# A change to a kernel

A Trainium2 kernel in raw Bass. Each change is traced through the code before it is run; then its result is given, and at the end why.

## The inputs

From the reference program:

~~~python
kernel_name = 'mk_adj_preln_d1_adj_r2_a94aad'
_drawn_inputs = setup_inputs
def setup_inputs(seed: int=0):
    np.random.seed(seed)
    _w = jnp.asarray
    def _rec_inputs():
        import jax
        import jax.numpy as jnp
        _gk = jax.random.key(seed)
        x = 7.22e-05 + 1 * jax.random.normal(jax.random.fold_in(_gk, 1), (8, 1024, 512), jnp.float32)
        _a = jax.random.bernoulli(jax.random.fold_in(_gk, 2), 0.015625, (8, 1024, 1024))
        _a = jnp.logical_or(_a, jnp.swapaxes(_a, -1, -2))
        _a = jnp.logical_or(_a, jnp.eye(1024, dtype=bool))
        _af = _a.astype(jnp.float32)
        _af = _af * jax.random.uniform(jax.random.fold_in(_gk, 3), (8, 1024, 1024), jnp.float32, 0.05, 4.42607)
        adj = _af
        return (x, adj)
    x, adj = _rec_inputs()
    def _L0_gnn_setup():
        import jax, jax.numpy as jnp
        import numpy as np
        NUM_HEADS = 16
        key = jax.random.key(seed)
        ks = jax.random.split(key, 7)
        B, N, D = (16, 256, 512)
        return {'x': jax.random.normal(ks[0], (B, N, D), dtype=jnp.float32), 'spatial_encoding': jax.random.normal(ks[1], (B, N, N), dtype=jnp.float32), 'edge_encoding': jax.random.normal(ks[2], (B, N, N), dtype=jnp.float32), 'Wq': jax.random.normal(ks[3], (D, D), dtype=jnp.float32) * D ** (-0.5), 'Wk': jax.random.normal(ks[4], (D, D), dtype=jnp.float32) * D ** (-0.5), 'Wv': jax.random.normal(ks[5], (D, D), dtype=jnp.float32) * D ** (-0.5), 'Wo': jax.random.normal(ks[6], (D, D), dtype=jnp.float32) * D ** (-0.5)}
    _L0_gnn_all = _L0_gnn_setup()
    _L0_gnn_in = {k: v for k, v in _L0_gnn_all.items() if k in ('Wq', 'Wk', 'Wv', 'Wo')}
    del _L0_gnn_all
    return {'x': x, 'adj': adj, 'L0_gnn_Wq': _L0_gnn_in['Wq'], 'L0_gnn_Wk': _L0_gnn_in['Wk'], 'L0_gnn_Wv': _L0_gnn_in['Wv'], 'L0_gnn_Wo': _L0_gnn_in['Wo']}
def setup_inputs(seed=0):
    import zlib
    import numpy as np
    out = dict(_drawn_inputs(seed))
    spreads = {}
    factors = {'L0_gnn_Wq': 3.331, 'L0_gnn_Wk': 3.282}
    for name, (base, spread) in spreads.items():
        noise = np.random.default_rng([zlib.crc32(name.encode()), seed]).standard_normal(out[name].shape)
        drawn = base * np.exp(spread * noise) if base else spread * noise
        out[name] = jnp.asarray(drawn.astype(out[name].dtype))
    for name, factor in factors.items():
        out[name] = (out[name] * factor).astype(out[name].dtype)
    return out
~~~

## The kernel

This version passes the check below.

~~~python
from contextlib import ExitStack
import numpy as np
import concourse.bass as bass
from concourse import mybir
ALU = mybir.AluOpType
ACT = mybir.ActivationFunctionType
AX = mybir.AxisListType
F32 = mybir.dt.float32
F32R = mybir.dt.float32r
I32 = mybir.dt.int32
P = 128
B, N, D, HEADS = 8, 1024, 512, 16
HD = D // HEADS
HPG = P // HD
G = HEADS // HPG
NT = N // P
MC = N // P
DC = D // P
HALF = N // 2
UPG = NT * HPG
U = G * UPG
PAIR = 2 * HPG
NP = U // PAIR
LEAF = 64
EPS = 1e-5
NEWTON = 3
RSQRT_BITS = float(0x5F3759DF)
QSCALE = float(D) ** -0.5 / 2.0
HI, LO = 0, 1
PRODUCTS = ((HI, HI), (HI, LO), (LO, HI))
PROJECT = ((1, "k", 0), (6, "k", 1), (15, "q", 0), (20, "q", 1),
           (23, "v", 0), (25, "vt", 0), (27, "v", 1), (29, "vt", 1))
SIDE = [(g * UPG + s, kind, g + 1, i) for g in range(G - 1) for s, kind, i in PROJECT]
LAST = (G - 1) * UPG
SIDE += [(LAST + 2 * t + 1, "ln", G, t) for t in range(NT)]
SIDE += [(LAST + s, kind, G, i) for s, kind, i in (
    (17, "k", 0), (18, "out", 0), (19, "out", 1), (22, "k", 1), (25, "out", 2), (26, "q", 0),
    (27, "out", 3), (30, "q", 1), (31, "out", 4))]
SIDE += [(U, kind, G, i) for kind, i in (
    ("v", 0), ("vt", 0), ("out", 5), ("v", 1), ("vt", 1), ("out", 6), ("out", 7))]
LEAD = 2
SIDE += [(PAIR * (n + 1), "r", 0, n) for n in range(NP)]
SIDE.sort(key=lambda s: (s[0], s[1] != "r"))
assert all(sum(s[0] == u for s in SIDE) <= 1 for u in range(U))
FIRST = [(0, "ln", 0, t) for t in range(NT)] + [(0, kind, 0, i) for _, kind, i in PROJECT]
SPLIT = ("k", "q", "ln")
N_SIDE, N_FIRST = len(SIDE), len(FIRST)
N_SPLIT = sum(s[1] in SPLIT for s in SIDE)
N_FIRST_SPLIT = sum(s[1] in SPLIT for s in FIRST)
STACKS = 4 * HPG
def at_slot(slot):
    for n, (at, kind, g, i) in enumerate(SIDE):
        if at == slot:
            yield n, sum(t[1] in SPLIT for t in SIDE[:n]), kind, g, i
def first_pieces():
    for n, (_, kind, g, i) in enumerate(FIRST):
        yield n, sum(t[1] in SPLIT for t in FIRST[:n]), kind, g, i
def number(kind, g, i):
    return next(n for n, s in enumerate(SIDE) if s[1:] == (kind, g, i))
def unit(u):
    g, s = divmod(u, UPG)
    return g, s // HPG, s % HPG
WEIGHTS = ("k", "q", "v")
def weight_load(kind, g):
    return len(WEIGHTS) * g + WEIGHTS.index(kind)
def adj_attention_block(nc, x, adj, wq, wk, wv, wo, y):
    with ExitStack() as ctx:
        def sb(name, shape, dt=F32):
            return ctx.enter_context(nc.sbuf_tensor(name, shape, dt))
        def sem(name):
            return ctx.enter_context(nc.semaphore(name))
        w_split = nc.dram_tensor("w_split", [3, G, P, 2 * DC * P], F32, kind="Internal").ap()
        o_split = nc.dram_tensor("o_split", [2, G, P, N], F32, kind="Internal").ap()
        ident = sb("ident", [P, P])
        hT = [sb("hT_hi", [P, DC, N], F32R), sb("hT_lo", [P, DC, N], F32R)]
        w_proj = sb("w_proj", [P, 2, 2, DC, P], F32R)
        w_out = sb("w_out", [P, 2, DC, D], F32R)
        qf = sb("qf", [P, 2, HALF], F32R)
        kf = sb("kf", [P, 2, HALF], F32R)
        vTh = sb("vTh", [P, HALF])
        q_stack = sb("q_stack", [P, HPG, N], F32R)
        k_stack = sb("k_stack", [P, 2, HPG, N], F32R)
        v_sb = sb("v_sb", [P, 2, MC, P])
        adj_sb = sb("adj_sb", [P, 2, N])
        neg_a = sb("neg_a", [P, 2, N])
        prob = sb("prob", [P, 2, N])
        probT = sb("probT", [P, HPG, MC, 2 * P])
        x_ln = sb("x_ln", [P, 2, D])
        x_res = sb("x_res", [P, 2, D])
        o_norm = sb("o_norm", [P, 2 * P])
        recT = sb("recT", [P, 2 * P])
        o_hl = sb("o_hl", [P, 2, 2 * P], F32R)
        o_in = sb("o_in", [P, 2, 2, G, P], F32R)
        tree = sb("tree", [P, 512 + 256 + 128])
        leaf = sb("leaf", [P, 2, PAIR, LEAF])
        neg_max = sb("neg_max", [P, 2, PAIR])
        neg_sum = sb("neg_sum", [P, PAIR])
        nonzero = sb("nonzero", [P, PAIR])
        rec_sum = sb("rec_sum", [P, PAIR])
        rec = sb("rec", [P, PAIR])
        row_sum = sb("row_sum", [P, 2, PAIR])
        rec_rep = sb("rec_rep", [P, 2, HPG, HD])
        bn = sb("bn", [P, 6])
        mean_var = sb("mean_var", [P, 2])
        var_eps, rstd, newton = sb("var_eps", [P, 1]), sb("rstd", [P, 1]), sb("newton", [P, 1])
        ps = ctx.enter_context(nc.psum_tensor("ps", [P, 8, HALF], F32))
        side = ps[:, 7, :]
        heads_out = ps[:, 6, 0:2 * P]
        s_apart = sem("waits_carried_apart")
        s_zero, s_ident = sem("ident_zeroed"), sem("ident_ready")
        s_wload = [sem(f"weights_loaded_{i}") for i in range(4)]
        s_wt, s_whi, s_wlo = sem("weights_turned"), sem("weights_hi"), sem("weights_lo")
        s_wst = sem("weights_stored")
        s_adj = [sem("adj_loaded_0"), sem("adj_loaded_1")]
        s_x = [sem("x_ln_loaded_0"), sem("x_ln_loaded_1")]
        s_xr = [sem("x_res_loaded_0"), sem("x_res_loaded_1")]
        s_wp = [sem("w_proj_loaded_0"), sem("w_proj_loaded_1")]
        s_oin = [sem("o_in_loaded_0"), sem("o_in_loaded_1")]
        s_kst = sem("k_stacked")
        s_qst = [sem("q_stacked_0"), sem("q_stacked_1")]
        s_qk, s_max, s_exp = sem("scores_ready"), sem("max_ready"), sem("probs_ready")
        s_tree1, s_leaf = sem("scores_read_by_gpsimd"), sem("leaf_ready")
        s_tree = sem("tree_step")
        s_turn = sem("probs_turned")
        s_copy = [sem("first_half_copied"), sem("second_half_copied")]
        s_rr, s_rstep = sem("rec_rep_ready"), sem("rec_step")
        s_pv = sem("heads_ready")
        s_norm, s_ohi, s_olo = sem("o_norm_ready"), sem("o_hi_ready"), sem("o_lo_ready")
        s_ost = sem("o_stored")
        s_piece, s_hi, s_evac = sem("piece_ready"), sem("piece_hi"), sem("piece_evacuated")
        s_bn, s_mv, s_ve, s_guess = sem("bn_ready"), sem("mean_var_ready"), sem("var_eps_ready"), sem("rstd_guessed")
        s_newton, s_xn = sem("newton_step"), sem("xn_ready")
        s_y = [sem("y_stored_0"), sem("y_stored_1")]
        w_dram = (wk, wq, wv, wo)
        w_stage = [hT[0][:].rearrange("p c (h e) -> p (c h) e", h=2), hT[1][:].rearrange("p c (h e) -> p (c h) e", h=2),
                   k_stack[:, 0].rearrange("p c (h e) -> p (c h) e", h=2), w_out[:].rearrange("p s c e -> p (s c) e")]
        w_raw = probT[:].rearrange("p h c n -> p (h c n)").rearrange("p (w o d) -> p w o d", w=4, o=DC)
        block = ctx.enter_context(nc.Block())
        def pieces_before(b):
            return 0 if b is None else N_FIRST + b * N_SIDE
        def splits_before(b):
            return 0 if b is None else N_FIRST_SPLIT + b * N_SPLIT
        def groups_before(b):
            return 0 if b is None else b * G
        def norms_before(b):
            return 0 if b is None else NT + b * NT
        def apart(eng):
            eng.sem_inc(s_apart, 1)
        @block.sync
        def _(sp):
            def load_weights(load):
                g, which = divmod(load, len(WEIGHTS))
                sp.dma_start(w_proj[:, load % 2].rearrange("p s c e -> p (s c e)").bitcast(F32),
                             w_split[which, g % G]).then_inc(s_wp[load % 2], 16)
            def stack(kind, g, half):
                cols = slice(half * HALF, (half + 1) * HALF)
                for h in range(HPG):
                    dims = slice(h * HD, (h + 1) * HD)
                    for r in range(4):
                        rows = slice(r * HD, (r + 1) * HD)
                        if kind == "k":
                            sp.dma_start(k_stack[rows, g % 2, h, cols].bitcast(F32),
                                         kf[dims, r % 2, :].bitcast(F32)).then_inc(s_kst, 16)
                        else:
                            sp.dma_start(q_stack[rows, h, cols].bitcast(F32),
                                         qf[dims, r // 2, :].bitcast(F32)).then_inc(s_qst[half], 16)
            def load_x(b, t):
                sp.dma_start(x_ln[:, t % 2, :], x[b, t * P:(t + 1) * P, :]).then_inc(s_x[t % 2], 16)
            def load_adj(b, t):
                sp.dma_start(adj_sb[:, t % 2, :], adj[b, t * P:(t + 1) * P, :]).then_inc(s_adj[t % 2], 16)
            def store_heads(b, n):
                cols = slice((n % 4) * 2 * P, (n % 4 + 1) * 2 * P)
                sp.wait_ge(s_ohi, b * NP + n + 1)
                apart(sp)
                sp.wait_ge(s_olo, b * NP + n + 1)
                apart(sp)
                sp.dma_start(o_split[:, n // 4, :, cols].rearrange("s p n -> p s n"),
                             o_hl[:].bitcast(F32)).then_inc(s_ost, 16)
            def load_out_inputs(b, t):
                rows = slice(t * P, (t + 1) * P)
                if t >= 2:
                    sp.wait_ge(s_y[t % 2], 16 * (b * (NT // 2) + t // 2))
                    apart(sp)
                sp.dma_start(x_res[:, t % 2, :], x[b, rows, :]).then_inc(s_xr[t % 2], 16)
                sp.wait_ge(s_ost, 16 * (b * NP + (G - 1) * 4 + t // 2 + 1))
                apart(sp)
                for part in (HI, LO):
                    sp.dma_start(o_in[:, t % 2, part].bitcast(F32), o_split[part, :, :, rows].rearrange("g p n -> p g n")
                                 ).then_inc(s_oin[t % 2], 16)
            def after_piece(b, xb, n, kind, g, i):
                done = pieces_before(b) + n + 1
                if kind == "ln" and i + 2 < NT:
                    sp.wait_ge(s_piece, done)
                    apart(sp)
                    load_x(xb, i + 2)
                if kind == "k" or (kind == "q" and (i == 0 or b is None)):
                    if b is not None and kind == "q":
                        sp.wait_ge(s_qk, b * U + (g - 1) * UPG + UPG // 2)
                        apart(sp)
                    sp.wait_ge(s_evac, done)
                    apart(sp)
                    stack(kind, g, i)
                if kind in WEIGHTS and i == 1:
                    sp.wait_ge(s_piece, done)
                    apart(sp)
                    load_weights(weight_load(kind, g) + 2)
                if kind == "out":
                    sp.wait_ge(s_evac, done)
                    apart(sp)
                    sp.dma_start(y[b, i * P:(i + 1) * P, :], x_res[:, i % 2, :]).then_inc(s_y[i % 2], 16)
            for i, w in enumerate(w_dram):
                sp.dma_start(w_raw[:, i], w.rearrange("(o p) d -> p o d", p=P)).then_inc(s_wload[i], 16)
            load_x(0, 0)
            load_x(0, 1)
            load_adj(0, 0)
            for i in range(len(WEIGHTS)):
                sp.wait_ge(s_whi, DC * (i + 1))
                sp.wait_ge(s_wlo, DC * (i + 1))
                for g in range(G):
                    sp.dma_start(w_split[i, g].rearrange("p (s e) -> p s e", e=P),
                                 w_stage[i][:, :, g * P:(g + 1) * P].bitcast(F32)).then_inc(s_wst, 16)
            sp.wait_ge(s_wst, 16 * len(WEIGHTS) * G)
            load_weights(0)
            load_weights(1)
            for n, _, kind, g, i in first_pieces():
                after_piece(None, 0, n, kind, g, i)
            with sp.Fori(0, B) as b:
                nb = (b + 1) % B
                for u in range(U):
                    g, s = divmod(u, UPG)
                    if s % HPG == 0:
                        t = u // HPG + 1
                        if u:
                            sp.wait_ge(s_max, b * U + u)
                            apart(sp)
                        load_adj(b if t < NT * G else nb, t % NT)
                    if u > 0:
                        for n, _, kind, pg, i in at_slot(u - 1):
                            after_piece(b, nb, n, kind, pg, i)
                    if s == UPG - 1:
                        sp.wait_ge(s_qk, b * U + (g + 1) * UPG)
                        apart(sp)
                        sp.wait_ge(s_evac, pieces_before(b) + number("q", g + 1, 1) + 1)
                        apart(sp)
                        stack("q", g + 1, 1)
                    if u >= PAIR + 3 and (u - 3) % PAIR == 0:
                        store_heads(b, (u - 3) // PAIR - 1)
                    if u in (LAST - 4, LAST - 3):
                        load_x(nb, u - LAST + 4)
                    for t, at in ((0, 13), (1, 13), (2, 21), (3, 21), (4, 29), (5, 29)):
                        if u == LAST + at:
                            load_out_inputs(b, t)
                for n, _, kind, pg, i in at_slot(U - 1):
                    after_piece(b, nb, n, kind, pg, i)
                store_heads(b, NP - 1)
                load_out_inputs(b, NT - 2)
                for n, _, kind, pg, i in at_slot(U):
                    after_piece(b, nb, n, kind, pg, i)
                    if kind == "out" and i == NT - 3:
                        load_out_inputs(b, NT - 1)
                for i in range(2):
                    sp.wait_ge(s_y[i], 16 * (b * (NT // 2) + NT // 2))
                    apart(sp)
            for i in range(2):
                sp.wait_ge(s_y[i], 16 * B * NT // 2)
                apart(sp)
                sp.wait_ge(s_wp[i], 16 * (B * G * len(WEIGHTS) // 2 + (3 if i == 0 else 2)))
                apart(sp)
            sp.wait_ge(s_adj[0], 16 * (B * G * NT // 2 + 1))
            apart(sp)
        @block.gpsimd
        def _(pool):
            def rstd_of(k):
                pool.wait_ge(s_guess, k + 1)
                for step in range(NEWTON):
                    done = (k * NEWTON + step) * 4
                    pool.tensor_tensor(newton[:], rstd[:], rstd[:], ALU.mult).then_inc(s_newton, 1)
                    pool.wait_ge(s_newton, done + 1)
                    pool.tensor_tensor(newton[:], newton[:], var_eps[:], ALU.mult).then_inc(s_newton, 1)
                    pool.wait_ge(s_newton, done + 2)
                    apart(pool)
                    pool.tensor_scalar(newton[:], newton[:], -0.5, 1.5, ALU.mult, ALU.add).then_inc(s_newton, 1)
                    pool.wait_ge(s_newton, done + 3)
                    pool.tensor_tensor(rstd[:], rstd[:], newton[:], ALU.mult).then_inc(s_newton, 1)
                    if step + 1 < NEWTON:
                        pool.wait_ge(s_newton, done + 4)
            pool.memset(ident[:], 0.0).then_inc(s_zero, 1)
            pool.wait_ge(s_zero, 1)
            pool.affine_select(out=ident[:], in_=ident[:], compare_op=ALU.not_equal, fill=1.0, base=0,
                               pattern=[[-1, P]], channel_multiplier=1).then_inc(s_ident, 1)
            for t in range(NT):
                rstd_of(t)
            with pool.Fori(0, B) as b:
                for u in range(U):
                    n = u // PAIR
                    done = b * U + u
                    pool.wait_ge(s_max, done + 1)
                    pool.tensor_tensor(tree[:, 0:512], neg_a[:, u % 2, 0:512], neg_a[:, u % 2, 512:1024],
                                       ALU.add).then_inc(s_tree1, 1)
                    pool.wait_ge(s_tree1, done + 1)
                    pool.tensor_tensor(tree[:, 512:768], tree[:, 0:256], tree[:, 256:512],
                                       ALU.add).then_inc(s_tree, 1)
                    pool.wait_ge(s_tree, done * 2 + 1)
                    pool.tensor_tensor(tree[:, 768:896], tree[:, 512:640], tree[:, 640:768],
                                       ALU.add).then_inc(s_tree, 1)
                    pool.wait_ge(s_tree, done * 2 + 2)
                    pool.tensor_tensor(leaf[:, n % 2, u % PAIR, :], tree[:, 768:832], tree[:, 832:896],
                                       ALU.add).then_inc(s_leaf, 1)
                    if u >= LAST and (u - LAST) % 2 == 0 and (u - LAST) // 2 < NT:
                        rstd_of(norms_before(b) + (u - LAST) // 2)
        @block.tensor
        def _(pe):
            def scores(b, u):
                g, t, h = unit(u)
                if u >= 2:
                    pe.wait_ge(s_max, b * U + u - 1)
                if u % UPG == 0:
                    pe.wait_ge(s_kst, 16 * 2 * STACKS * (b * G + g + 1))
                    pe.wait_ge(s_qst[0], 16 * STACKS * (b * G + g + 1))
                if u % UPG == UPG // 2:
                    pe.wait_ge(s_qst[1], 16 * STACKS * (b * G + g + 1))
                for half in range(2):
                    mm = pe.matmul(ps[:, 2 * (u % 2) + half, :], q_stack[:, h, t * P:(t + 1) * P],
                                   k_stack[:, g % 2, h, half * HALF:(half + 1) * HALF], start=True, stop=True)
                mm.then_inc(s_qk, 1)
            def turn_probs(b, u):
                pe.wait_ge(s_exp, b * U + u + 1)
                for half in range(2):
                    if u:
                        pe.wait_ge(s_copy[half], b * U + u)
                    for c in range(4):
                        mm = pe.transpose(ps[:, 4 + half, c * P:(c + 1) * P],
                                          prob[:, u % 2, (4 * half + c) * P:(4 * half + c + 1) * P], ident[:])
                    mm.then_inc(s_turn, 1)
            def times_v(b, n):
                g = n // 4
                if n:
                    pe.wait_ge(s_norm, b * NP + n)
                pe.wait_ge(s_copy[0], b * U + PAIR * (n + 1))
                pe.wait_ge(s_copy[1], b * U + PAIR * (n + 1))
                pe.wait_ge(s_evac, pieces_before(b) + (number("vt", g, 1) + 1 if g else 0))
                for c in range(MC):
                    for h in range(HPG):
                        mm = pe.matmul(ps[h * HD:(h + 1) * HD, 6, 0:2 * P], v_sb[:, g % 2, c, h * HD:(h + 1) * HD],
                                       probT[:, h, c, :], start=(c == 0), stop=(c == MC - 1))
                mm.then_inc(s_pv, 1)
            def piece(b, n, kind, g, i):
                if n or b is not None:
                    pe.wait_ge(s_evac, pieces_before(b) + n)
                if kind in WEIGHTS:
                    load = weight_load(kind, g)
                    if i == 0:
                        loads = 0 if b is None else b * (G * len(WEIGHTS) // 2)
                        pe.wait_ge(s_wp[load % 2], 16 * (loads + load // 2 + 1))
                    for k, (c, (pw, ph)) in enumerate((c, p) for c in range(DC) for p in PRODUCTS):
                        mm = pe.matmul(side, w_proj[:, load % 2, pw, c, :], hT[ph][:, c, i * HALF:(i + 1) * HALF],
                                       start=(k == 0), stop=(k == DC * len(PRODUCTS) - 1))
                elif kind == "vt":
                    for c in range(4):
                        mm = pe.transpose(side[:, c * P:(c + 1) * P], vTh[:, c * P:(c + 1) * P], ident[:])
                elif kind == "ln":
                    pe.wait_ge(s_xn, norms_before(b) + i + 1)
                    for c in range(DC):
                        mm = pe.transpose(side[:, c * P:(c + 1) * P], x_ln[:, i % 2, c * P:(c + 1) * P], ident[:])
                elif kind == "r":
                    pe.wait_ge(s_rr, b * NP + i + 1)
                    for j in range(2):
                        mm = pe.transpose(side[:, j * P:(j + 1) * P],
                                          rec_rep[:, j].rearrange("p h d -> p (h d)"), ident[:])
                else:
                    pe.wait_ge(s_oin[i % 2], 32 * (b * (NT // 2) + i // 2 + 1))
                    for k, (c, (po, pw)) in enumerate((c, p) for c in range(G) for p in PRODUCTS):
                        mm = pe.matmul(side, o_in[:, i % 2, po, c, :], w_out[:, pw, c, :],
                                       start=(k == 0), stop=(k == G * len(PRODUCTS) - 1))
                mm.then_inc(s_piece, 1)
            pe.wait_ge(s_ident, 1)
            for k in range(4 * DC):
                w, ic = divmod(k, DC)
                if ic == 0:
                    pe.wait_ge(s_wload[w], 16)
                if k >= 4:
                    pe.wait_ge(s_wlo, k - 3)
                for oc in range(DC):
                    mm = pe.transpose(ps[:, k % 4, oc * P:(oc + 1) * P],
                                      w_raw[:, w, oc, ic * P:(ic + 1) * P], ident[:])
                mm.then_inc(s_wt, 1)
            pe.wait_ge(s_wlo, 4 * DC)
            for n, _, kind, g, i in first_pieces():
                piece(None, n, kind, g, i)
            for u in range(LEAD):
                scores(0, u)
            with pe.Fori(0, B) as b:
                for u in range(U):
                    scores(b, u + LEAD)
                    turn_probs(b, u)
                    if u and u % PAIR == 0:
                        times_v(b, u // PAIR - 1)
                    for n, _, kind, g, i in at_slot(u):
                        piece(b, n, kind, g, i)
                times_v(b, NP - 1)
                for n, _, kind, g, i in at_slot(U):
                    piece(b, n, kind, g, i)
        @block.scalar
        def _(act):
            def probs(b, u):
                n = u // PAIR
                act.wait_ge(s_max, b * U + u + 1)
                if u >= 2:
                    act.wait_ge(s_turn, (b * U + u - 1) * 2)
                act.activation(prob[:, u % 2, :], neg_a[:, u % 2, :], ACT.Exp,
                               bias=neg_max[:, n % 2, u % PAIR:u % PAIR + 1], scale=-1.0,
                               accum_out=row_sum[:, n % 2, u % PAIR:u % PAIR + 1]).then_inc(s_exp, 1)
            def copy_turned(b, u):
                _, t, h = unit(u)
                act.wait_ge(s_turn, (b * U + u) * 2 + 1)
                if u >= PAIR:
                    act.wait_ge(s_pv, b * NP + u // PAIR)
                act.copy(probT[:, h, 0:4, (t % 2) * P:(t % 2 + 1) * P],
                         ps[:, 4, :].rearrange("p (c n) -> p c n", n=P)).then_inc(s_copy[0], 1)
            def split_hi(b, n, m, kind, g, i):
                if kind not in SPLIT:
                    return
                act.wait_ge(s_piece, pieces_before(b) + n + 1)
                if kind == "k":
                    if b is not None or i:
                        act.wait_ge(s_kst, 16 * STACKS * (groups_before(b) * 2 + 2 * g + i))
                    act.copy(kf[:, HI, :], side).then_inc(s_hi, 1)
                elif kind == "q":
                    if b is not None or i:
                        act.wait_ge(s_qst[1 - i], 16 * STACKS * (groups_before(b) + g + i))
                    act.mul(qf[:, HI, :], side, QSCALE).then_inc(s_hi, 1)
                else:
                    act.activation(hT[HI][:, :, i * P:(i + 1) * P], side.rearrange("p (c n) -> p c n", n=P),
                                   ACT.Relu).then_inc(s_hi, 1)
            def heads_hi(b, n):
                act.wait_ge(s_norm, b * NP + n + 1)
                if n:
                    act.wait_ge(s_ost, 16 * (b * NP + n))
                act.copy(o_hl[:, HI, :], o_norm[:]).then_inc(s_ohi, 1)
            for k in range(4 * DC):
                w, ic = divmod(k, DC)
                act.wait_ge(s_wt, k + 1)
                act.copy(w_stage[w][:, HI * DC + ic, :], ps[:, k % 4, :]).then_inc(s_whi, 1)
            act.wait_ge(s_wst, 16 * len(WEIGHTS) * G)
            for n, m, kind, g, i in first_pieces():
                split_hi(None, n, m, kind, g, i)
            probs(0, 0)
            with act.Fori(0, B) as b:
                for u in range(U):
                    probs(b, u + 1)
                    if u:
                        for n, m, kind, g, i in at_slot(u - 1):
                            split_hi(b, n, m, kind, g, i)
                    copy_turned(b, u)
                    if u > PAIR and u % PAIR == 1:
                        heads_hi(b, u // PAIR - 1)
                heads_hi(b, NP - 1)
                for n, m, kind, g, i in at_slot(U):
                    split_hi(b, n, m, kind, g, i)
        @block.vector
        def _(dve):
            def bias_and_max(b, u):
                _, t, _ = unit(u)
                n = u // PAIR
                tile = u // HPG
                dve.wait_ge(s_qk, b * U + u + 1)
                if u % HPG == 0:
                    dve.wait_ge(s_adj[tile % 2], 16 * (b * (G * NT // 2) + tile // 2 + 1))
                if u >= 2:
                    dve.wait_ge(s_exp, b * U + u - 1)
                    dve.wait_ge(s_tree1, b * U + u - 1)
                apart(dve)
                dve.tensor_tensor_reduce(
                    neg_a[:, u % 2, :], ps[:, 2 * (u % 2):2 * (u % 2) + 2, :].rearrange("p h m -> p (h m)"),
                    adj_sb[:, tile % 2, :], -2.0, 3.0e38, ALU.add, ALU.min,
                    neg_max[:, n % 2, u % PAIR:u % PAIR + 1]).then_inc(s_max, 1)
            def copy_turned(b, u):
                _, t, h = unit(u)
                dve.wait_ge(s_turn, (b * U + u) * 2 + 2)
                if u >= PAIR:
                    dve.wait_ge(s_pv, b * NP + u // PAIR)
                dve.tensor_copy(probT[:, h, 4:8, (t % 2) * P:(t % 2 + 1) * P],
                                ps[:, 5, :].rearrange("p (c n) -> p c n", n=P)).then_inc(s_copy[1], 1)
            def reciprocals(b, n):
                steps = (b * NP + n) * 5
                dve.wait_ge(s_leaf, b * U + PAIR * (n + 1))
                dve.wait_ge(s_exp, b * U + PAIR * (n + 1))
                dve.tensor_reduce(neg_sum[:], leaf[:, n % 2], AX.X, ALU.add).then_inc(s_rstep, 1)
                dve.reciprocal(rec_sum[:], row_sum[:, n % 2]).then_inc(s_rstep, 1)
                dve.tensor_scalar(nonzero[:], neg_max[:, n % 2], 0.0, None, ALU.not_equal).then_inc(s_rstep, 1)
                dve.wait_ge(s_rstep, steps + 3)
                dve.scalar_tensor_tensor(nonzero[:], neg_sum[:], 0.0, nonzero[:], ALU.not_equal, ALU.max
                                         ).then_inc(s_rstep, 1)
                dve.wait_ge(s_rstep, steps + 4)
                dve.tensor_tensor(rec[:], nonzero[:], rec_sum[:], ALU.mult).then_inc(s_rstep, 1)
                dve.wait_ge(s_rstep, steps + 5)
                dve.tensor_copy(rec_rep[:].rearrange("p j h d -> p (j h) d"),
                                rec[:].unsqueeze(2).to_broadcast([P, PAIR, HD])).then_inc(s_rr, 1)
            def tile_stats(b, t):
                k = norms_before(b) + t
                loads = (t // 2 + 1) if b is None else (b * (NT // 2) + NT // 2 + t // 2 + 1)
                dve.wait_ge(s_x[t % 2], 16 * loads)
                dve.bn_stats(bn[:], x_ln[:, t % 2, :]).then_inc(s_bn, 1)
                dve.wait_ge(s_bn, k + 1)
                apart(dve)
                dve.bn_aggr(mean_var[:], bn[:]).then_inc(s_mv, 1)
                dve.wait_ge(s_mv, k + 1)
                dve.tensor_scalar(var_eps[:], mean_var[:, 1:2], EPS, None, ALU.add).then_inc(s_ve, 1)
                dve.wait_ge(s_ve, k + 1)
                dve.tensor_scalar(rstd[:].bitcast(I32), var_eps[:].bitcast(I32), -0.5, RSQRT_BITS,
                                  ALU.mult, ALU.add).then_inc(s_guess, 1)
            def tile_norm(b, t):
                k = norms_before(b) + t
                dve.wait_ge(s_newton, (k + 1) * NEWTON * 4)
                dve.tensor_scalar(x_ln[:, t % 2, :], x_ln[:, t % 2, :], mean_var[:, 0:1], rstd[:, 0:1],
                                  ALU.subtract, ALU.mult).then_inc(s_xn, 1)
            def evacuate(b, n, m, kind, g, i):
                dve.wait_ge(s_piece, pieces_before(b) + n + 1)
                if kind in SPLIT:
                    dve.wait_ge(s_hi, splits_before(b) + m + 1)
                side_c = side.rearrange("p (c n) -> p c n", n=P)
                if kind == "k":
                    op = dve.scalar_tensor_tensor(kf[:, LO, :], side, 1.0, kf[:, HI, :].bitcast(F32),
                                                  ALU.mult, ALU.subtract)
                elif kind == "q":
                    op = dve.scalar_tensor_tensor(qf[:, LO, :], side, QSCALE, qf[:, HI, :].bitcast(F32),
                                                  ALU.mult, ALU.subtract)
                elif kind == "ln":
                    rows = slice(i * P, (i + 1) * P)
                    op = dve.scalar_tensor_tensor(hT[LO][:, :, rows], side_c, 0.0, hT[HI][:, :, rows].bitcast(F32),
                                                  ALU.max, ALU.subtract)
                elif kind == "v":
                    op = dve.tensor_copy(vTh[:], side)
                elif kind == "vt":
                    op = dve.tensor_copy(v_sb[:, g % 2, 4 * i:4 * i + 4, :], side_c)
                elif kind == "r":
                    op = dve.tensor_copy(recT[:], side[:, 0:2 * P])
                else:
                    dve.wait_ge(s_xr[i % 2], 16 * (b * (NT // 2) + i // 2 + 1))
                    op = dve.tensor_tensor(x_res[:, i % 2, :], side, x_res[:, i % 2, :], ALU.add)
                op.then_inc(s_evac, 1)
                if kind == "r":
                    dve.wait_ge(s_pv, b * NP + i + 1)
                    dve.wait_ge(s_evac, pieces_before(b) + n + 1)
                    dve.tensor_tensor(o_norm[:], heads_out, recT[:], ALU.mult).then_inc(s_norm, 1)
            def heads_lo(b, n):
                dve.wait_ge(s_ohi, b * NP + n + 1)
                dve.tensor_tensor(o_hl[:, LO, :], o_norm[:], o_hl[:, HI, :].bitcast(F32), ALU.subtract
                                  ).then_inc(s_olo, 1)
            for k in range(4 * DC):
                w, ic = divmod(k, DC)
                dve.wait_ge(s_whi, k + 1)
                dve.scalar_tensor_tensor(w_stage[w][:, LO * DC + ic, :], ps[:, k % 4, :], 1.0,
                                         w_stage[w][:, HI * DC + ic, :].bitcast(F32),
                                         ALU.mult, ALU.subtract).then_inc(s_wlo, 1)
            dve.wait_ge(s_wst, 16 * len(WEIGHTS) * G)
            for n, m, kind, g, i in first_pieces():
                if kind == "ln":
                    tile_stats(None, i)
                    tile_norm(None, i)
                evacuate(None, n, m, kind, g, i)
            for u in range(LEAD):
                bias_and_max(0, u)
            with dve.Fori(0, B) as b:
                for u in range(U):
                    bias_and_max(b, u + LEAD)
                    if u % PAIR == 2 and u > PAIR:
                        heads_lo(b, u // PAIR - 1)
                    if u:
                        for n, m, kind, g, i in at_slot(u - 1):
                            evacuate(b, n, m, kind, g, i)
                    if u > LAST and (u - LAST) % 2 and (u - LAST) // 2 < NT:
                        tile_norm(b, (u - LAST) // 2)
                    copy_turned(b, u)
                    if u and u % PAIR == 0:
                        reciprocals(b, u // PAIR - 1)
                    if u >= LAST and (u - LAST) % 2 == 0 and (u - LAST) // 2 < NT:
                        tile_stats(b, (u - LAST) // 2)
                reciprocals(b, NP - 1)
                for n, m, kind, g, i in at_slot(U - 1):
                    evacuate(b, n, m, kind, g, i)
                for n, m, kind, g, i in at_slot(U):
                    evacuate(b, n, m, kind, g, i)
                    if kind == "r":
                        heads_lo(b, NP - 1)
_INS = ["x", "adj", "L0_gnn_Wq", "L0_gnn_Wk", "L0_gnn_Wv", "L0_gnn_Wo"]
def kernel(**inputs):
    import concourse.bacc as bacc
    from concourse.bass_utils import run_bass_kernel_spmd
    nc = bacc.Bacc("TRN2", target_bir_lowering=False, num_devices=1)
    arrays, args = {}, []
    for name in _INS:
        a = np.ascontiguousarray(inputs[name])
        arrays[f"in_{name}"] = a
        args.append(nc.dram_tensor(f"in_{name}", a.shape, mybir.dt.from_np(a.dtype), kind="ExternalInput").ap())
    out = nc.dram_tensor("out_y", (B, N, D), F32, kind="ExternalOutput").ap()
    adj_attention_block(nc, *args, out)
    r = run_bass_kernel_spmd(nc, [arrays], core_ids=[0])
    return r.results[0]["out_y"]
~~~

## The check

Each version is built for the chip and then run in the instruction-level simulator with its race detector on. The run must end, and the outputs must be finite and agree with the reference within bounds. A version can fail by a data race, a semaphore race, a deadlock, NaN or inf, wrong values, a read of memory that it has not written, or a refusal by the build. The simulator fills memory that was never written with NaN and refuses most reads of bytes that still belong to an earlier tile. The race detector takes semaphore waits and drains, with what follows from them, as order. Queue order serves between TensorE's matmuls and transposes, except in the row-tile case below; on another engine it does not order a compute instruction's write after an earlier compute instruction's read, whatever the distance. It also counts as data races, when nothing orders them, two engines on one PSUM bank and 32-partition quadrant, reads included; two matmuls from different row tiles of one tiling mode into one bank and quadrant; and two Pool instructions in which different Q7 cores both read or both write the same 16 partitions, the cores being counted from each operand's start partition. A wait on an engine's compute instruction covers its earlier compute instructions. Most reads of SBUF or PSUM bytes last written under another tensor's name are refused, padding included.

## Change 1, to the kernel above

~~~diff
--- before.py
+++ after.py
@@ -21,28 +21,29 @@
 U = G * UPG
 PAIR = 2 * HPG
 NP = U // PAIR
-LEAF = 64
+LEAF = 128
 EPS = 1e-5
 NEWTON = 3
 RSQRT_BITS = float(0x5F3759DF)
 QSCALE = float(D) ** -0.5 / 2.0
 HI, LO = 0, 1
 PRODUCTS = ((HI, HI), (HI, LO), (LO, HI))
-PROJECT = ((1, "k", 0), (6, "k", 1), (15, "q", 0), (20, "q", 1),
-           (23, "v", 0), (25, "vt", 0), (27, "v", 1), (29, "vt", 1))
-SIDE = [(g * UPG + s, kind, g + 1, i) for g in range(G - 1) for s, kind, i in PROJECT]
+PROJECT_QK = (("k", 0), ("k", 1), ("q", 0), ("q", 1))
+PROJECT_V = (("v", 0), ("vt", 0), ("v", 1), ("vt", 1))
+SIDE = [(1 + 2 * s, kind, 0, i) for s, (kind, i) in enumerate(PROJECT_V)]
+SIDE += [(g * UPG + s, kind, g + 1, i) for g in range(G - 1)
+         for s, (kind, i) in zip((9, 13, 17, 21, 23, 25, 27, 29), PROJECT_QK + PROJECT_V)]
 LAST = (G - 1) * UPG
 SIDE += [(LAST + 2 * t + 1, "ln", G, t) for t in range(NT)]
 SIDE += [(LAST + s, kind, G, i) for s, kind, i in (
     (17, "k", 0), (18, "out", 0), (19, "out", 1), (22, "k", 1), (25, "out", 2), (26, "q", 0),
     (27, "out", 3), (30, "q", 1), (31, "out", 4))]
-SIDE += [(U, kind, G, i) for kind, i in (
-    ("v", 0), ("vt", 0), ("out", 5), ("v", 1), ("vt", 1), ("out", 6), ("out", 7))]
+SIDE += [(U, "out", G, i) for i in (5, 6, 7)]
 LEAD = 2
 SIDE += [(PAIR * (n + 1), "r", 0, n) for n in range(NP)]
 SIDE.sort(key=lambda s: (s[0], s[1] != "r"))
 assert all(sum(s[0] == u for s in SIDE) <= 1 for u in range(U))
-FIRST = [(0, "ln", 0, t) for t in range(NT)] + [(0, kind, 0, i) for _, kind, i in PROJECT]
+FIRST = [(0, "ln", 0, t) for t in range(NT)] + [(0, kind, 0, i) for kind, i in PROJECT_QK]
 SPLIT = ("k", "q", "ln")
 N_SIDE, N_FIRST = len(SIDE), len(FIRST)
 N_SPLIT = sum(s[1] in SPLIT for s in SIDE)
@@ -55,6 +56,12 @@
 def first_pieces():
     for n, (_, kind, g, i) in enumerate(FIRST):
         yield n, sum(t[1] in SPLIT for t in FIRST[:n]), kind, g, i
+def beside_product(u):
+    return u > 0 and u % PAIR == 0
+def scores_in(u):
+    if beside_product(u):
+        return [u + LEAD, u + LEAD + 1]
+    return [] if beside_product(u - 1) else [u + LEAD]
 def number(kind, g, i):
     return next(n for n, s in enumerate(SIDE) if s[1:] == (kind, g, i))
 def unit(u):
@@ -88,11 +95,10 @@
         x_ln = sb("x_ln", [P, 2, D])
         x_res = sb("x_res", [P, 2, D])
         o_norm = sb("o_norm", [P, 2 * P])
-        recT = sb("recT", [P, 2 * P])
         o_hl = sb("o_hl", [P, 2, 2 * P], F32R)
         o_in = sb("o_in", [P, 2, 2, G, P], F32R)
-        tree = sb("tree", [P, 512 + 256 + 128])
-        leaf = sb("leaf", [P, 2, PAIR, LEAF])
+        tree = sb("tree", [P, 2, 512])
+        leaf = sb("leaf", [P, PAIR, LEAF])
         neg_max = sb("neg_max", [P, 2, PAIR])
         neg_sum = sb("neg_sum", [P, PAIR])
         nonzero = sb("nonzero", [P, PAIR])
@@ -100,9 +106,9 @@
         rec = sb("rec", [P, PAIR])
         row_sum = sb("row_sum", [P, 2, PAIR])
         rec_rep = sb("rec_rep", [P, 2, HPG, HD])
-        bn = sb("bn", [P, 6])
-        mean_var = sb("mean_var", [P, 2])
-        var_eps, rstd, newton = sb("var_eps", [P, 1]), sb("rstd", [P, 1]), sb("newton", [P, 1])
+        row_stats = sb("row_stats", [P, 11])
+        bn, mean_var = row_stats[:, 0:6], row_stats[:, 6:8]
+        var_eps, rstd, newton = row_stats[:, 8:9], row_stats[:, 9:10], row_stats[:, 10:11]
         ps = ctx.enter_context(nc.psum_tensor("ps", [P, 8, HALF], F32))
         side = ps[:, 7, :]
         heads_out = ps[:, 6, 0:2 * P]
@@ -120,11 +126,11 @@
         s_qst = [sem("q_stacked_0"), sem("q_stacked_1")]
         s_qk, s_max, s_exp = sem("scores_ready"), sem("max_ready"), sem("probs_ready")
         s_tree1, s_leaf = sem("scores_read_by_gpsimd"), sem("leaf_ready")
-        s_tree = sem("tree_step")
+        s_tree2, s_leafsum = sem("tree_second_step"), sem("leaves_summed")
         s_turn = sem("probs_turned")
         s_copy = [sem("first_half_copied"), sem("second_half_copied")]
         s_rr, s_rstep = sem("rec_rep_ready"), sem("rec_step")
-        s_pv = sem("heads_ready")
+        s_pv1, s_pv = sem("first_chunks_read"), sem("heads_ready")
         s_norm, s_ohi, s_olo = sem("o_norm_ready"), sem("o_hi_ready"), sem("o_lo_ready")
         s_ost = sem("o_stored")
         s_piece, s_hi, s_evac = sem("piece_ready"), sem("piece_hi"), sem("piece_evacuated")
@@ -264,7 +270,7 @@
             for i in range(2):
                 sp.wait_ge(s_y[i], 16 * B * NT // 2)
                 apart(sp)
-                sp.wait_ge(s_wp[i], 16 * (B * G * len(WEIGHTS) // 2 + (3 if i == 0 else 2)))
+                sp.wait_ge(s_wp[i], 16 * (B * G * len(WEIGHTS) // 2 + 2))
                 apart(sp)
             sp.wait_ge(s_adj[0], 16 * (B * G * NT // 2 + 1))
             apart(sp)
@@ -284,6 +290,22 @@
                     pool.tensor_tensor(rstd[:], rstd[:], newton[:], ALU.mult).then_inc(s_newton, 1)
                     if step + 1 < NEWTON:
                         pool.wait_ge(s_newton, done + 4)
+            def halve_first(b, u):
+                pool.wait_ge(s_max, b * U + u + 1)
+                if u >= 2:
+                    pool.wait_ge(s_leaf, b * U + u - 1)
+                pool.tensor_tensor(tree[:, u % 2, :], neg_a[:, u % 2, 0:512], neg_a[:, u % 2, 512:1024],
+                                   ALU.add).then_inc(s_tree1, 1)
+            def halve_second(b, u):
+                pool.wait_ge(s_tree1, b * U + u + 1)
+                pool.tensor_tensor(tree[:, u % 2, 0:256], tree[:, u % 2, 0:256], tree[:, u % 2, 256:512],
+                                   ALU.add).then_inc(s_tree2, 1)
+            def halve_last(b, u):
+                pool.wait_ge(s_tree2, b * U + u + 1)
+                if u >= PAIR and u % PAIR == 0:
+                    pool.wait_ge(s_leafsum, b * NP + u // PAIR)
+                pool.tensor_tensor(leaf[:, u % PAIR, :], tree[:, u % 2, 0:128], tree[:, u % 2, 128:256],
+                                   ALU.add).then_inc(s_leaf, 1)
             pool.memset(ident[:], 0.0).then_inc(s_zero, 1)
             pool.wait_ge(s_zero, 1)
             pool.affine_select(out=ident[:], in_=ident[:], compare_op=ALU.not_equal, fill=1.0, base=0,
@@ -292,22 +314,13 @@
                 rstd_of(t)
             with pool.Fori(0, B) as b:
                 for u in range(U):
-                    n = u // PAIR
-                    done = b * U + u
-                    pool.wait_ge(s_max, done + 1)
-                    pool.tensor_tensor(tree[:, 0:512], neg_a[:, u % 2, 0:512], neg_a[:, u % 2, 512:1024],
-                                       ALU.add).then_inc(s_tree1, 1)
-                    pool.wait_ge(s_tree1, done + 1)
-                    pool.tensor_tensor(tree[:, 512:768], tree[:, 0:256], tree[:, 256:512],
-                                       ALU.add).then_inc(s_tree, 1)
-                    pool.wait_ge(s_tree, done * 2 + 1)
-                    pool.tensor_tensor(tree[:, 768:896], tree[:, 512:640], tree[:, 640:768],
-                                       ALU.add).then_inc(s_tree, 1)
-                    pool.wait_ge(s_tree, done * 2 + 2)
-                    pool.tensor_tensor(leaf[:, n % 2, u % PAIR, :], tree[:, 768:832], tree[:, 832:896],
-                                       ALU.add).then_inc(s_leaf, 1)
+                    halve_first(b, u)
+                    if u:
+                        halve_last(b, u - 1)
+                    halve_second(b, u)
                     if u >= LAST and (u - LAST) % 2 == 0 and (u - LAST) // 2 < NT:
                         rstd_of(norms_before(b) + (u - LAST) // 2)
+                halve_last(b, U - 1)
         @block.tensor
         def _(pe):
             def scores(b, u):
@@ -338,11 +351,13 @@
                     pe.wait_ge(s_norm, b * NP + n)
                 pe.wait_ge(s_copy[0], b * U + PAIR * (n + 1))
                 pe.wait_ge(s_copy[1], b * U + PAIR * (n + 1))
-                pe.wait_ge(s_evac, pieces_before(b) + (number("vt", g, 1) + 1 if g else 0))
+                pe.wait_ge(s_evac, pieces_before(b) + number("vt", g, 1) + 1)
                 for c in range(MC):
                     for h in range(HPG):
                         mm = pe.matmul(ps[h * HD:(h + 1) * HD, 6, 0:2 * P], v_sb[:, g % 2, c, h * HD:(h + 1) * HD],
                                        probT[:, h, c, :], start=(c == 0), stop=(c == MC - 1))
+                    if c == MC // 2 - 1:
+                        mm.then_inc(s_pv1, 1)
                 mm.then_inc(s_pv, 1)
             def piece(b, n, kind, g, i):
                 if n or b is not None:
@@ -391,9 +406,12 @@
                 scores(0, u)
             with pe.Fori(0, B) as b:
                 for u in range(U):
-                    scores(b, u + LEAD)
+                    for ahead in scores_in(u)[:1]:
+                        scores(b, ahead)
                     turn_probs(b, u)
-                    if u and u % PAIR == 0:
+                    for ahead in scores_in(u)[1:]:
+                        scores(b, ahead)
+                    if beside_product(u):
                         times_v(b, u // PAIR - 1)
                     for n, _, kind, g, i in at_slot(u):
                         piece(b, n, kind, g, i)
@@ -414,7 +432,7 @@
                 _, t, h = unit(u)
                 act.wait_ge(s_turn, (b * U + u) * 2 + 1)
                 if u >= PAIR:
-                    act.wait_ge(s_pv, b * NP + u // PAIR)
+                    act.wait_ge(s_pv1, b * NP + u // PAIR)
                 act.copy(probT[:, h, 0:4, (t % 2) * P:(t % 2 + 1) * P],
                          ps[:, 4, :].rearrange("p (c n) -> p c n", n=P)).then_inc(s_copy[0], 1)
             def split_hi(b, n, m, kind, g, i):
@@ -447,10 +465,13 @@
             probs(0, 0)
             with act.Fori(0, B) as b:
                 for u in range(U):
-                    probs(b, u + 1)
+                    if not beside_product(u - 1):
+                        probs(b, u + 1)
                     if u:
                         for n, m, kind, g, i in at_slot(u - 1):
                             split_hi(b, n, m, kind, g, i)
+                    if beside_product(u):
+                        probs(b, u + 2)
                     copy_turned(b, u)
                     if u > PAIR and u % PAIR == 1:
                         heads_hi(b, u // PAIR - 1)
@@ -482,18 +503,19 @@
                 dve.tensor_copy(probT[:, h, 4:8, (t % 2) * P:(t % 2 + 1) * P],
                                 ps[:, 5, :].rearrange("p (c n) -> p c n", n=P)).then_inc(s_copy[1], 1)
             def reciprocals(b, n):
-                steps = (b * NP + n) * 5
+                steps = (b * NP + n) * 4
                 dve.wait_ge(s_leaf, b * U + PAIR * (n + 1))
                 dve.wait_ge(s_exp, b * U + PAIR * (n + 1))
-                dve.tensor_reduce(neg_sum[:], leaf[:, n % 2], AX.X, ALU.add).then_inc(s_rstep, 1)
+                dve.tensor_reduce(neg_sum[:], leaf[:], AX.X, ALU.add).then_inc(s_leafsum, 1)
                 dve.reciprocal(rec_sum[:], row_sum[:, n % 2]).then_inc(s_rstep, 1)
                 dve.tensor_scalar(nonzero[:], neg_max[:, n % 2], 0.0, None, ALU.not_equal).then_inc(s_rstep, 1)
-                dve.wait_ge(s_rstep, steps + 3)
+                dve.wait_ge(s_leafsum, b * NP + n + 1)
+                dve.wait_ge(s_rstep, steps + 2)
                 dve.scalar_tensor_tensor(nonzero[:], neg_sum[:], 0.0, nonzero[:], ALU.not_equal, ALU.max
                                          ).then_inc(s_rstep, 1)
+                dve.wait_ge(s_rstep, steps + 3)
+                dve.tensor_tensor(rec[:], nonzero[:], rec_sum[:], ALU.mult).then_inc(s_rstep, 1)
                 dve.wait_ge(s_rstep, steps + 4)
-                dve.tensor_tensor(rec[:], nonzero[:], rec_sum[:], ALU.mult).then_inc(s_rstep, 1)
-                dve.wait_ge(s_rstep, steps + 5)
                 dve.tensor_copy(rec_rep[:].rearrange("p j h d -> p (j h) d"),
                                 rec[:].unsqueeze(2).to_broadcast([P, PAIR, HD])).then_inc(s_rr, 1)
             def tile_stats(b, t):
@@ -534,7 +556,7 @@
                 elif kind == "vt":
                     op = dve.tensor_copy(v_sb[:, g % 2, 4 * i:4 * i + 4, :], side_c)
                 elif kind == "r":
-                    op = dve.tensor_copy(recT[:], side[:, 0:2 * P])
+                    op = dve.tensor_copy(o_norm[:], side[:, 0:2 * P])
                 else:
                     dve.wait_ge(s_xr[i % 2], 16 * (b * (NT // 2) + i // 2 + 1))
                     op = dve.tensor_tensor(x_res[:, i % 2, :], side, x_res[:, i % 2, :], ALU.add)
@@ -542,7 +564,7 @@
                 if kind == "r":
                     dve.wait_ge(s_pv, b * NP + i + 1)
                     dve.wait_ge(s_evac, pieces_before(b) + n + 1)
-                    dve.tensor_tensor(o_norm[:], heads_out, recT[:], ALU.mult).then_inc(s_norm, 1)
+                    dve.tensor_tensor(o_norm[:], heads_out, o_norm[:], ALU.mult).then_inc(s_norm, 1)
             def heads_lo(b, n):
                 dve.wait_ge(s_ohi, b * NP + n + 1)
                 dve.tensor_tensor(o_hl[:, LO, :], o_norm[:], o_hl[:, HI, :].bitcast(F32), ALU.subtract
@@ -563,7 +585,8 @@
                 bias_and_max(0, u)
             with dve.Fori(0, B) as b:
                 for u in range(U):
-                    bias_and_max(b, u + LEAD)
+                    for ahead in scores_in(u)[:1]:
+                        bias_and_max(b, ahead)
                     if u % PAIR == 2 and u > PAIR:
                         heads_lo(b, u // PAIR - 1)
                     if u:
@@ -571,11 +594,13 @@
                             evacuate(b, n, m, kind, g, i)
                     if u > LAST and (u - LAST) % 2 and (u - LAST) // 2 < NT:
                         tile_norm(b, (u - LAST) // 2)
-                    copy_turned(b, u)
-                    if u and u % PAIR == 0:
+                    if beside_product(u):
                         reciprocals(b, u // PAIR - 1)
                     if u >= LAST and (u - LAST) % 2 == 0 and (u - LAST) // 2 < NT:
                         tile_stats(b, (u - LAST) // 2)
+                    for ahead in scores_in(u)[1:]:
+                        bias_and_max(b, ahead)
+                    copy_turned(b, u)
                 reciprocals(b, NP - 1)
                 for n, m, kind, g, i in at_slot(U - 1):
                     evacuate(b, n, m, kind, g, i)
~~~

### Trace

1. The diff, hunk by hunk.
- Constants: `LEAF` 64→128. Group 0's v and vt pieces go from `FIRST` to `SIDE` slots 1, 3, 5, 7. Groups 1..3 move to slots 9, 13, 17, 21, 23, 25, 27, 29 of the group before. Slot U keeps r and out 5..7.
- `beside_product` and `scores_in`: new issue order for scores, max and probs.
- SBUF: `recT` is gone, `tree` becomes [P,2,512], `leaf` becomes [P,PAIR,128] with one copy, and `row_stats` replaces five small tensors.
- Semaphores: `s_tree2`, `s_leafsum`, `s_pv1` are added and `s_tree` goes. The final `s_wp` wait changes.
- Pool: `halve_first`, `halve_last`, `halve_second`, pipelined over two units.
- PE: the vt wait in `times_v`, the `s_pv1` increment, the order of scores.
- ACT: `copy_turned` waits `s_pv1`; probs are reordered.
- DVE: `reciprocals` counts, r evacuates into `o_norm` which is then multiplied in place, `copy_turned` comes last.

2. Slots. r sits at 8, 16, ..., 128. Slots 1..7 odd and 9, 13, 17, 21, 23, 25, 27, 29 are no multiples of 8, and the last group keeps its old numbers, so the one-piece assert holds.

3. Weights. The prologue loads 0 and 1, then k0 triggers 2 and q0 triggers 3. In the loop v0 triggers 4 and so on up to q of group 4 with 15: six per slot per trip. v0 is load 2, slot 0, and waits 16*(6b+2); loads 0 and 2 plus six per trip give exactly that. The final value, 48+2 loads in each slot, agrees with the new `+ 2`.

4. v data. Does v0 read the right `hT`? ln of the next batch runs at LAST+1..LAST+15, after v of group 3 (slot 91), and v0 reads it in the following trip. `times_v(0)` at u=8 waits for `number("vt", g, 1) + 1`; DVE evacuates slot 7 in its u=8 pass without needing the product. `v_sb[:, 0]` was last read for group 2, and DVE's wait on the later vt piece covers those PE reads.

5. Deadlock around u=8. PE: scores 10, turn 8, scores 11, product 0, r. DVE: max 10, vt, `reciprocals(0)`, max 11, copy 8. ACT: probs 9, split, probs 10, copy 8.
- `reciprocals(0)` needs `s_leaf` 8, which is `halve_last(7)` in Pool's u=8 pass; that sits behind only `halve_first(8)`, met by `s_max` 9.
- Max 11 needs `s_exp` 10 (probs 9) and `s_tree1` 10, `halve_first(9)`, which needs `s_leaf` 8.
- `halve_last(8)` waits `s_leafsum` 1, incremented before max 11.
- probs 10 needs turn 8, which needs copies of 7. DVE's copy 8 needs `s_pv` 1, and the product needs only copies of 0..7 and vt.
No cycle. At u=104 `tile_stats` precedes max 107, so Pool's `rstd_of(4)` is released before `halve_first(105)` is needed.

6. `s_pv1`. It is incremented on the last head of chunk 3; matmuls complete in program order, as the Trainium skill's TensorE page says, so ACT's overwrite of chunks 0..3 is covered. At u=0 of a later trip the wait is skipped, but `s_turn` of unit 0 comes from a transpose after `times_v(b, NP-1)`, so it covers that product.

7. `o_norm`. r's copy overwrites what ACT and `heads_lo(n-1)` read. DVE waited on `s_ohi`; its own earlier read is covered because PE's r waits `s_rr`, which DVE raised after `heads_lo(n-1)`, and DVE then waits `s_piece`. The in-place product waits `s_evac`.

8. `tree` across the loop edge. `halve_first(b+1, 0)` skips `s_leaf`, since `if u >= 2`. Slot 0 was read by `halve_last(126)`; `halve_last(127)` has waited on `s_tree2` of `halve_second(127)`, issued after that read. Slot 1: `halve_second(b+1, 0)` waits on `halve_first(b+1, 0)`, issued after `halve_last(127)`. Both are covered within Pool.

9. `leaf` has lost its second copy. Who protects the reduction `dve.tensor_reduce(neg_sum[:], leaf[:], AX.X, ALU.add)`? Inside a trip, `if u >= PAIR and u % PAIR == 0` waits `s_leafsum` at u=8, 16, ..., 120, so reductions 0..14 are covered. Reduction 15 runs in `reciprocals(b, NP-1)` after the unit loop. The next write of `leaf[:, 0, :]` is `halve_last(b+1, 0)`, with u=0: the condition is false, so only `s_tree2` is waited on, which is Pool's own.

10. Does another wait order it? Before that write Pool waits `s_max` for units 0 and 1 of the next trip, values (b+1)*128+1 and +2. `scores_in(126)` is [128] and `scores_in(127)` is [129], so DVE raises both in passes 126 and 127, ahead of reduction 15. `s_leaf`, `s_tree1` and `s_tree2` are Pool's own increments. No `s_newton` or `s_guess` wait falls there: the last `rstd_of` is at LAST+14. Pool's loop is its own, and the printed lines put no cross-engine wait at its edge.

11. So for b=0: Pool does `halve_last(127)` (`s_leaf`=128), loops, `halve_first(0)`, `halve_second(0)`, `halve_first(1)`, then writes `leaf[:, 0, :]`. DVE's reduction 15 waits `s_leaf` 128 and `s_exp` 128 and reads all eight rows. Nothing makes the write wait for that read. In the old code reduction 15 read copy 1 and unit 0 wrote copy 0, so the wait was not needed there. `leaf[:, 1, :]` and later rows are equally open until a later `s_max` raised after the reduction reaches Pool.

12. Remaining places. `row_stats` slices are disjoint columns of one tensor with their old semaphores. `neg_max` and `row_sum` keep two copies, and units 128 and 129 write copy 0 while reduction 15 uses copy 1. `s_rstep` now counts four per call: 2, 3, 4 match the waits.

13. Weighing: one fault, an unordered Pool write against a DVE read of `leaf` at the first trip edge. The detector goes by order, not by time, so a reduction that usually finishes earlier does not excuse it. Nothing before it in trip 0 appears to fail. A data race is forecast.

Verdict before the run: it fails with a data race (chance of passing: 5 in 100).

### Result

The version failed with a data race.

~~~text
RaceCondition: Single-core race (core 0)
WRITE(leaf) without proper synchronization with prior op READ(leaf) which is DVE instruction #676, but this WRITE is only synchronized with DVE instructions through #673.
Prior Instruction I-11513 : DVE TensorReduce wait:S[probs_ready]>=R[DVE_tmp_11457] out=[dt.float32@neg_sum_set:[[8, 128], [1, 8]]] in=[dt.float32@leaf_set:[[1024, 128], [128, 8], [1, 128]]] op=AluOpType.add axis=AxisListType.X  update:S[leaves_summed]++1
Current Instruction I-1348 :  PL TensorTensor wait:S[tree_second_step]>=R[Pool_tmp_1337] out=[dt.float32@leaf_set:[[1024, 128], [1, 128]]] in=[dt.float32@tree_set:[[1024, 128], [1, 128]], dt.float32@tree_set+128:[[1024, 128], [1, 128]]] op=AluOpType.add  update:S[leaf_ready]++1
~~~

## Trying a fix

Steps 9 to 11 already found this fault. The `WRITE(leaf)` is `halve_last` for unit 0 of a later trip; the prior DVE #676 is reduction 15, while that write is synchronized only through #673. Missing is a wait on `s_leafsum`, which `u >= PAIR` excludes at u=0.

~~~diff
--- before.py
+++ after.py
@@ -303,5 +303,5 @@
             def halve_last(b, u):
                 pool.wait_ge(s_tree2, b * U + u + 1)
-                if u >= PAIR and u % PAIR == 0:
+                if u % PAIR == 0:
                     pool.wait_ge(s_leafsum, b * NP + u // PAIR)
                 pool.tensor_tensor(leaf[:, u % PAIR, :], tree[:, u % 2, 0:128], tree[:, u % 2, 128:256],
~~~

At u=0 the wait becomes `b * NP`: zero in the first trip, and every reduction of the earlier trips afterwards, so reduction 15 precedes the write. Reduction 15 needs `s_leaf` 128 and `s_exp` 128 for b=0; `halve_last(127)` has been issued before Pool can block, and DVE needs nothing later from Pool to get there. No cycle appears. The remaining risk is a second fault hidden behind this race, but the other buffers look ordered across the edge. Chance of passing: 88 in 100.

The patched version passed the check.

The run confirms that the check ends without a race once unit 0 waits too; the patched version was not run on a chip. The patch cures the fault: in every later trip the write of `leaf[:, 0, :]` now follows reduction 15. It gives up the overlap of that write, and of `halve_second` for unit 1 queued behind it on Pool, with the reduction, and keeps the single `leaf` and the rest of the change.

## Why change 1 failed

The deciding rule comes from the check: another engine's read must be covered by a semaphore wait or a drain, or by what follows from them, before the bytes are rewritten. The kernel before the change had the same loop edge, but `leaf[:, n % 2]` put reduction 15 on copy 1 and unit 0 on copy 0.

The Trainium skill's architecture page calls unsynchronised access by independent engines a real hazard, so a chip could mix the two trips' sums. `neg_sum` feeds only a `not_equal` zero test, so visible damage is uncertain; not run.

The trace in hindsight. The forecast before the first run was right, and steps 9 and 10 decided it.

Step 11 is false in "`leaf[:, 1, :]` and later rows are equally open". `halve_last(1)` follows `halve_first(2)`, whose `s_max` for unit 2 of the new trip is raised in DVE's pass 0, after reduction 15. Only row 0 is open.

The patched version's pass settles the doubts on weights, the order around u=8, `s_pv1`, `o_norm` and `tree`, in the simulator only.

To carry over. When a double buffer becomes single inside a hardware loop, check the first write of the next trip against the last read of the previous one, above all where the guarding wait is skipped for the first units and the last read stands after the unit loop.
